# A change to a kernel

A Trainium2 kernel in raw Bass. Each change is traced through the code before it is run; then its result is given, and at the end why.

## The inputs

From the reference program:

~~~python
kernel_name = 'mk_xattn_ffn_d1_seqx_r8_581a45'
~~~

The reference program's inputs, by name, type and shape:

~~~text
x: float32 [16, 128, 256]
ctx_2048: float32 [16, 128, 256]
L0_xattn_theta_w: float32 [64, 128]
L0_xattn_theta_b: float32 [64]
L0_xattn_phi_w: float32 [64, 128]
L0_xattn_phi_b: float32 [64]
L0_xattn_g_w: float32 [64, 128]
L0_xattn_g_b: float32 [64]
L0_xattn_ln_gamma: float32 [64, 256]
L0_xattn_ln_beta: float32 [64, 256]
L0_xattn_out_w: float32 [128, 64]
L0_xattn_out_b: float32 [128]
L0_ffn_Wg: float32 [16, 256]
L0_ffn_W1: float32 [16, 176, 256]
L0_ffn_W3: float32 [16, 176, 256]
L0_ffn_W2: float32 [16, 256, 176]
L0_ffn_Ws1: float32 [352, 256]
L0_ffn_Ws3: float32 [352, 256]
L0_ffn_Ws2: float32 [256, 352]
~~~

## The kernel

This version passes the check below. Parts that the changes do not touch are left out, as marked.

~~~python
from contextlib import ExitStack
import numpy as np
import concourse.bass as bass
from concourse import mybir
ALU = mybir.AluOpType
ACT = mybir.ActivationFunctionType
AX = mybir.AxisListType
F32 = mybir.dt.float32
F16 = mybir.dt.float16
I32 = mybir.dt.int32
U32 = mybir.dt.uint32
P = 128
B = 16
T = 256
L = 64
NE = 16
# ... lines 17 to 21 left out
TOPK = 4
EPS = 1e-5
WS = 64.0
REGION = B * P + P
NT = (B * P * TOPK + NE * (P - 1)) // P + 1
NT += -NT % 8
SLOTS = NE * REGION
# ... lines 29 to 31 left out
WU = W13 + W2
ROW32 = T + 2 * NE
ROW = 2 * ROW32
TOKENS = B * P
COLS = {}
_at = 0
for _n, _w in (("ident", P), ("mean", P), ("lower", NG * NG), ("rank", TOPK * NE), ("carry", 4 * NE),
               ("base", NE), ("first", B), ("pad", 1), ("tau", 1), ("half", NE), ("gamma", 2 * L), ("beta", 2 * L), ("gb", 2 * L),
               ("thw", L), ("phw", L), ("gw", L), ("wg", 2 * NE), ("outw", P), ("thb", 1), ("phb", 1)):
    COLS[_n] = (_at, _at + _w)
    _at += _w
# ... lines 43 to 50 stand in the diff
        def sem(name):
            return stack.enter_context(nc.semaphore(name))
        def span(at, n):
            return slice(at, at + n) if isinstance(at, int) else bass.ds(at, n)
        def wait(eng, s, n):
            if not isinstance(n, int) or n > 0:
                eng.wait_ge(s, n)
# ... lines 58 to 62 left out
        def c(name, rows=P):
            a, b = COLS[name]
            return par[0:rows, a:b]
        small_at = COLS["thw"][0]
        def small(name, part, rows=P):
            a, b = COLS[name]
            return small16[0:rows, part, a - small_at:b - small_at]
        x_all = sb("x_all", [P, B * T])
# ... lines 71 to 76 stand in the diff
        wst2 = sb("wst2", [FC, 2, 2 * T])
        small16 = sb("small16", [P, 2, SMALL], F16)
        xn16 = sb("xn16", [P, 2, 2, T], F16)
        ctx16 = sb("ctx16", [P, 2, 2, T], F16)
        st1 = sb("st1", [P, B, 6])
        mv1 = sb("mv1", [P, B, 2])
# ... lines 83 to 106 left out
        Q = 4
# ... lines 108 to 113 left out
        score = sb("score", [P, Q * NE])
# ... lines 115 to 123 left out
        sel = sb("sel", [P, Q * NE])
        sel16 = sb("sel16", [P, Q * NE], F16)
        cum = sb("cum", [P, Q * NE])
        base = sb("base", [P, NE])
        pad_rows = sb("pad_rows", [P, ROW32])
        slot = sb("slot", [P, Q * NE])
        onek = sb("onek", [P, Q * TOPK * NE])
        slot_f = sb("slot_f", [P, B * TOPK])
        slot_k = sb("slot_k", [P, B * TOPK], U32)
        cnt = sb("cnt", [P, NE])
        cnt_i = sb("cnt_i", [P, NE], I32)
        nt_a = sb("nt_a", [P, NE])
        nt_i = sb("nt_i", [P, NE], I32)
        nt_s = sb("nt_s", [P, NE], I32)
        nt_f = sb("nt_f", [P, NE])
        ntc = sb("ntc", [P, NE])
        ones_e = sb("ones_e", [P, NE])
        full = sb("full", [P, NE])
        before = sb("before", [P, NE])
        te = sb("te", [P, 1])
        first_t = sb("first_t", [P, 1])
# ... lines 145 to 153 stand in the diff
        hT = sb("hT", [FC, 2, 4 * P], F16)
# ... lines 155 to 174 stand in the diff
        ctx_in_s = [sem("ctx_in0"), sem("ctx_in1")]
        par_in, wst_in0, wst_in1 = sem("par_in"), sem("wst_in0"), sem("wst_in1")
        x_in = [sem(f"x_in{i}") for i in range(4)]
        wst_in = [wst_in0, wst_in1]
        names = ("stat_done aggr_done r1_eps r1_done small_hi small_lo base_set xn_ready xhi_ready xlo_ready "
                 "chi_ready clo_ready hrlo_ready xc_ready th_mm ph_mm thph_ready g_mm g_ready s_mm max_ready "
# ... lines 181 to 185 left out
                 "rank one_hot weights_set slots slots_by_rank slots_sum dest_set sel_ready pre_mm pre_read "
                 "slot_ready scattered zero_set counts_ready "
                 "table_v tab_set tab_mm table_ready tails_in out_written acc_v meta_set").split()
        S = {n: sem(n) for n in names}
        part_in = [sem(f"part_in{n}") for n in range(B // CB)]
        acc_done = sem("acc_done")
        FFN = "xt_mm xt_ready up_mm silu_ready h_ready hhi_ready hlo_ready ht_mm hT_ready dn_mm y_ready".split()
        SH = {n: sem(f"sh_{n}") for n in FFN}
        EX = {n: sem(f"ex_{n}") for n in FFN}
        LAG = {"hlo_ready": 3, "hT_ready": 3}
        RS = {n: [sem(f"ex_{n}{m}") for m in range(RING)] for n in LAG}
        def ring_count(name, t, rel=None):
            if isinstance(t, int):
                return 16 * (t // RING + 1) + (16 if t % RING >= RING - LAG[name] else 0)
            m = rel % RING
            return 4 * (t - m) + 16 + (16 if m >= RING - LAG[name] else 0)
        y_out = [sem(f"y_out{m}") for m in range(YR)]
        xt_in = [sem(f"xt_in{m}") for m in range(MR)]
        meta_in = [sem(f"meta_in{m}") for m in range(RING)]
# ... lines 205 to 211 left out
        def pipeline(eng, step, shared_step, between=None):
            between = between or (lambda stage, n: None)
            for s in range(FIRST):
                step(s, s % 4)
                between("A", s)
            with eng.Fori(FIRST, B - 3, 4) as i:
# ... lines 218 to 223 left out
        def shared_units(eng, shared_step, first, last, unroll, between):
            for b in range(first, first + unroll):
                for u in range(2):
                    shared_step(b, u, first, last)
                    between("S", 2 * b + u)
            if first + unroll < last:
                with eng.Fori(first + unroll, last) as b:
                    for u in range(2):
                        shared_step(b, u, first, last)
            for u in range(2):
                shared_step(last, u, first, last)
                between("S", 2 * last + u)
        def tile(s, v, lag, part, count=B):
            if not isinstance(s, int) or 0 <= s - lag < count:
                part(s - lag, (v - lag) % 4)
# ... lines 239 to 245 stand in the diff
                step(s, s, None)
            with eng.Fori(2 * RING, NT - BODY + 1, BODY) as i:
                for v in range(BODY):
                    if v % RING == 0:
                        r = eng.snap(4 * (i + v) + 16)
                    step(i + v, v, r)
            for s in range(NT, NT + lags):
                step(s, s % MR + MR, None)
        def load_four(eng, ap, top):
            _, values = nc.values_load_multi_w_load_instructions(
                ap, engines=(eng.engine,), min_val=0, max_val=top,
                skip_runtime_bounds_check_because="made on the chip from counts of tokens, within the bounds for any input")
            return values
        class TileValues:
            def __init__(self, eng, table, top):
                self.eng, self.table, self.top, self.of = eng, table, top, {}
            def load(self, t, at):
                self.of.update(zip(range(at, at + 4), load_four(self.eng, self.table[0:1, span(t, 4)], self.top)))
        def has(s, lag):
            return not isinstance(s, int) or 0 <= s - lag < NT
        def shared(n, lag, first, last):
            return not isinstance(n, int) or 2 * first <= n - lag < 2 * last
        U, H, Y = [TP, GP], [SP_, PT], [TS, HO]
# ... lines 269 to 272 left out
        def _(sp):
# ... lines 274 to 285 left out
            def load_weights(e, j):
                wait(sp, S["wl_ready"], e - 1)
                sp.dma_start(wst13[:, j, :], w13_in[span(e, 1), :, :].rearrange("a p f -> (a p) f")).then_inc(wst_in[j], 16)
                sp.dma_start(wst2[:, j, :], w2_in[span(e, 1), :, :].rearrange("a p f -> (a p) f")).then_inc(wst_in[j], 16)
            for e in range(2):
                load_weights(e, e)
            with sp.Fori(2, NU - 1, 2) as e:
                load_weights(e, 0)
                load_weights(e + 1, 1)
            sp.wait_ge(S["zero_set"], 1)
            sp.dma_start(scatter_rows[SLOTS:SLOTS + P, :], pad_rows[:, :]).then_inc(S["tails_in"], 16)
            sp.wait_ge(S["counts_ready"], 1)
            for e in range(0, NE, 4):
                counts = load_four(sp, cnt_i[0:1, e:e + 4], TOKENS)
                for j in range(4):
                    sp.dma_start(scatter_rows[bass.ds(counts[j] + (e + j) * REGION, P), :], pad_rows[:, :]).then_inc(S["tails_in"], 16)
            sp.wait_ge(S["tails_in"], 16 * (NE + 1))
            sp.wait_ge(S["scattered"], 16 * B * TOPK)
            sp.wait_ge(S["table_ready"], 1)
            def load_tile(t, m, r):
                if not isinstance(t, int) or t >= MR:
                    sp.wait_ge(EX["up_mm"], t - MR + 1)
                sp.dma_start_transpose(xT[:, m, :, :], scatter_rows[bass.ds(r, P), 0:T].bitcast(F16)).then_inc(xt_in[m], 16)
            for t in range(MR):
                if t % 4 == 0:
                    first = load_four(sp, row_i[:, t:t + 4], SLOTS)
                load_tile(t, t, first[t % 4])
            with sp.Fori(MR, NT - MR + 1, MR) as t:
                for m in range(MR):
                    if m % 4 == 0:
                        first = load_four(sp, row_i[:, span(t + m, 4)], SLOTS)
# ... lines 317 to 323 stand in the diff
                    sp.dma_start(part(n, k).rearrange("p (b t) -> p b t", t=T), rv[k][:, CB * n:CB * n + CB, :]).then_inc(part_in[n], 16)
            for n in range(B // CB):
                sp.wait_ge(acc_done, n + 1)
                sp.dma_start(ov[:, CB * n:CB * n + CB, :],
                             x_all[:, CB * n * T:CB * (n + 1) * T].rearrange("p (b t) -> p b t", t=T)).then_inc(S["out_written"], 16)
            sp.wait_ge(S["out_written"], 16 * B // CB)
        @block.scalar
        def _(act):
            A = nc.scalar.activation
            act.wait_ge(par_in, 32)
            def weights_high(s, u):
                j = u % 2
                act.wait_ge(wst_in[j], 16 * s + 32 - 16 * j)
                A(w[:, span(s * WU, 2 * UP1)], wst13[:, j, :], ACT.Copy, scale=WS)
                A(w[0:FC, span(s * WU + W13, 2 * T)], wst2[:, j, :], ACT.Copy, scale=WS).then_inc(S["wh_ready"], 1)
            def theta_phi(b, u):
# ... lines 340 to 342 left out
                wait(act, S["s_mm"], b - 1)
                A(th[:, j, :], TP[0:L, 0:T], ACT.Identity, bias=c("thb", L), scale=1 / WS)
                A(ph[:, j, :], TP[0:L, T:2 * T], ACT.Identity, bias=c("phb", L), scale=1 / WS).then_inc(S["thph_ready"], 1)
            def exps(b, u):
                j = u % 2
                act.wait_ge(S["max_ready"], b + 1)
                wait(act, S["pt_mm"], b - 1)
                wait(act, S["rs_ready"], b - 1)
                for h in range(2):
                    i = A(p_sb[:, j, h * T:(h + 1) * T], SP_[:, h * T:(h + 1) * T], ACT.Exp,
                          bias=nmax[:, j, h:h + 1], accum_out=psums[:, j, h:h + 1])
                i.then_inc(S["p_ready"], 1)
            def copy_pT(b, u):
                j = u % 2
                act.wait_ge(S["pt_mm"], b + 1)
                wait(act, S["t_mm"], b - 1)
                A(pT[:, j, :], PT, ACT.Copy).then_inc(S["pt_ready"], 1)
            def relu(b, u):
                j = u % 2
                act.wait_ge(S["ht_mm"], b + 1)
                wait(act, S["o_mm"], b - 1)
                A(hr16[0:L, j, 0, :], HO[0:L, 0:T], ACT.Relu).then_inc(S["hr_ready"], 1)
            def high(b, u):
                j = u % 2
                act.wait_ge(S["xn2_ready"], b + 1)
                A(rows_all[:, span(b * ROW, T)], xn2[:, j, :], ACT.Copy).then_inc(S["hi_ready"], 1)
            def normalised_high(b, u):
                act.wait_ge(S["xn_ready"], b + 1)
                wait(act, S["g_mm"], b - 1)
                wait(act, S["ph_mm"], b - 1)
                A(xn16[:, u % 2, 0, :], xn[:, u % 2, :], ACT.Copy).then_inc(S["xhi_ready"], 1)
            def context_high(b, u):
                if isinstance(b, int) and b in (0, 4):
                    act.wait_ge(ctx_in_s[b // 4], 16)
                wait(act, S["th_mm"], b - 1)
                A(ctx16[:, u % 2, 0, :], ctx_all[:, span(b * T, T)], ACT.Copy).then_inc(S["chi_ready"], 1)
            def copy_xT(b, u):
                act.wait_ge(S["xt_mm"], b + 1)
                A(xT_all[:, span(b * 4 * P, 4 * P)], XB16, ACT.Copy).then_inc(S["xt_ready"], 1)
            def route_exp(b0):
                act.wait_ge(S["route_z"], b0 + 4)
                A(qe[:, :], qz[:, :], ACT.Exp).then_inc(S["route_e"], 4)
# ... lines 385 to 395 left out
            def gate(G, n, j):
                act.wait_ge(G["up_mm"], n + 1)
                A(silu[:, j, :], U[j][:, 0:NF], ACT.Silu, scale=1 / WS).then_inc(G["silu_ready"], 1)
            def hidden_high(G, n, j):
                act.wait_ge(G["h_ready"], n + 1)
                wait(act, G["ht_mm"], n - 1)
                A(hh[:, j, 0:NF], hid[:, j, :], ACT.Copy).then_inc(G["hhi_ready"], 1)
            def sstep(b, u, first, last):
                n = 2 * b + u
                if shared(n, 0, first, last):
                    gate(SH, n, u)
                if shared(n, 1, first, last):
                    act.wait_ge(SH["ht_mm"], n)
                    wait(act, SH["dn_mm"], n - 2)
                    A(hT[:, 1 - u, :], H16[1 - u], ACT.Copy).then_inc(SH["hT_ready"], 1)
                if shared(n, 0, first, last):
                    hidden_high(SH, n, u)
            def between(stage, n):
# ... lines 414 to 449 stand in the diff
            expert_pipeline(act, estep)
            shared_units(act, sstep, B1, B, 1, lambda stage, n: None)
        @block.tensor
        def _(pe):
            mm, tr = nc.tensor.matmul, nc.tensor.transpose
# ... lines 455 to 457 left out
            def wparts(to, name, of, rows=P):
                for n, (wpart, part) in enumerate(((0, 0), (0, 1), (1, 0))):
                    i = mm(to, small(name, wpart, rows), of[:, part, :], start=n == 0, stop=n == 2)
                return i
            def theta(b, u):
                pe.wait_ge(S["clo_ready"], b + 1)
                wait(pe, S["thph_ready"], b)
# ... lines 465 to 468 left out
            def project_g(b, u):
                pe.wait_ge(S["xlo_ready"], b + 1)
                wait(pe, S["g_ready"], b)
# ... lines 472 to 476 left out
            def scores(b, u):
                j = u % 2
                pe.wait_ge(S["thph_ready"], b + 1)
                wait(pe, S["p_ready"], b)
# ... lines 481 to 483 left out
            def transpose_p(b, u):
                j = u % 2
                pe.wait_ge(S["p_ready"], b + 1)
                wait(pe, S["pt_ready"], b)
# ... lines 488 to 491 left out
            def attend(b, u):
# ... lines 493 to 495 left out
                wait(pe, S["gmv_done"], b)
# ... lines 497 to 505 left out
            def transpose_h(b, u):
                j = u % 2
                pe.wait_ge(S["hpre_ready"], b + 1)
                wait(pe, S["xr_ready"], b)
# ... lines 510 to 517 left out
            def transpose_rows(b, u):
                pe.wait_ge(S["lo_ready"], b + 1)
                wait(pe, S["xt_ready"], b)
                for k in range(4):
                    i = tr(XB16[:, k * P:(k + 1) * P], rows_all[:, span(b * ROW + k * P, P)], ident16)
                i.then_inc(S["xt_mm"], 1)
            def router(b, u):
                pe.wait_ge(S["xt_ready"], b + 1)
                wait(pe, S["lg_ready"], b)
                if u == AFTER_COUNT % 4 and (not isinstance(b, int) or b >= AFTER_COUNT):
                    pe.wait_ge(S["pre_read"], b - AFTER_COUNT + 4)
                for k in range(4):
                    for w in range(2):
                        i = mm(LB[:, u * NE:(u + 1) * NE], xT_all[:, span((b * 4 + k) * P, P)],
# ... lines 532 to 556 left out
            def up(done, j, xt, wcol):
                for k in range(2):
                    for wpart, part in ((0, 0), (0, 1), (1, 0)):
                        i = mm(U[j][:, 0:UP1], xt(2 * part + k), w[:, span(wcol + (2 * wpart + k) * UP1, UP1)],
# ... lines 561 to 566 left out
            def down(done, j, y, wcol, start, stop):
                for k in range(2):
                    for wpart, part in ((0, 0), (0, 1), (1, 0)):
                        i = mm(y[:, 0:T], hT[:, j, (2 * part + k) * P:(2 * part + k + 1) * P],
                               w[0:FC, span(wcol + W13 + (2 * wpart + k) * T, T)],
                               start=start and k == 0 and (wpart, part) == (0, 0), stop=stop and k == 1 and wpart == 1)
                i.then_inc(done, 1)
            def sstep(b, u, first, last):
# ... lines 575 to 580 left out
                if shared(n, 0, first, last):
                    wait(pe, SH["h_ready"], n - 1)
                    up(SH["up_mm"], u, lambda k: xT_all[:, span((b * 4 + k) * P, P)], u * WU)
                if shared(n, 1, first, last):
                    pe.wait_ge(SH["hlo_ready"], n)
                    wait(pe, SH["hT_ready"], n - 2)
                    transpose_hidden(SH["ht_mm"], 1 - u)
                if shared(n, 2, first, last):
                    if u == 0:
                        wait(pe, SH["y_ready"], b - 1)
                    pe.wait_ge(SH["hT_ready"], n - 1)
                    down(SH["dn_mm"], u, Y[0], u * WU, start=u == 0, stop=u == 1)
            def transpose_table():
                pe.wait_ge(S["tab_set"], 1)
                for n in range(3):
                    i = tr(LB[0:1, 256 + n * NT:256 + (n + 1) * NT], tab[0:NT, n:n + 1], ident[0:NT, 0:NT])
# ... lines 597 to 605 left out
            pe.wait_ge(SH["y_ready"], B1)
            for name in ("xr_ready", "xt_ready", "pre_read"):
                pe.wait_ge(S[name], B)
            weights = TileValues(pe, exp_i, (NU - 1) * WU)
            def estep(s, step_v, r):
                v = step_v % RING
                k = (v + 1) % 2
                def ready(name, lag):
                    t = s - lag
                    pe.wait_ge(RS[name][(v - lag) % RING], ring_count(name, t) if r is None else r)
                if r is not None and step_v == 0 or r is None and s == NT:
                    weights.load(s - 4, step_v - 4)
                if has(s, 0) and step_v % 4 == 0:
                    weights.load(s, step_v)
                if has(s, 3):
                    ready("hlo_ready", 3)
                    transpose_hidden(EX["ht_mm"], k)
                if has(s, 1):
                    m = (step_v - 1) % MR
                    pe.wait_ge(xt_in[m], 2 * (s - 1 - m) + 16)
                    wait(pe, EX["h_ready"], s - 2)
                    up(EX["up_mm"], k, lambda q: xT[:, m, q, :], weights.of[step_v - 1])
                if has(s, 3):
                    ready("hT_ready", 3)
                    if r is None and s >= NT:
                        pe.wait_ge(EX["y_ready"], s - 4)
                    down(EX["dn_mm"], k, Y[k], weights.of[step_v - 3], start=True, stop=True)
            expert_pipeline(pe, estep)
            pe.wait_ge(EX["y_ready"], NT)
            shared_units(pe, sstep, B1, B, 1, lambda stage, n: None)
# ... lines 636 to 642 stand in the diff
                for b in range(4 * n, 4 * n + 4):
                    V.bn_stats(st1[:, b, :], x_all[:, b * T:(b + 1) * T]).then_inc(S["stat_done"], 1)
                for b in range(4 * n, 4 * n + 4):
                    dve.wait_ge(S["stat_done"], b + 1)
                    V.bn_aggr(mv1[:, b, :], st1[:, b, :]).then_inc(S["aggr_done"], 1)
            V.memset(pad_rows[:, :], 0.0).then_inc(S["meta_set"], 1)
            V.memset(hr16[L:L + 1, :, 0, :], 1.0)
            V.memset(hr16[L:L + 1, :, 1, :], 0.0)
            stats1(0)
            dve.wait_ge(par_in, 32)
            for name, lag in LAG.items():
# ... lines 654 to 660 stand in the diff
            dve.wait_ge(S["small_hi"], 1)
            V.scalar_tensor_tensor(small16[:, 1, :], small32, WS, small16[:, 0, :], ALU.mult, ALU.subtract).then_inc(S["small_lo"], 1)
            def normalise(b, u):
                j = u % 2
                if isinstance(b, int) and b in R1_WAITS:
                    dve.wait_ge(S["r1_done"], R1_WAITS[b])
                wait(dve, S["xlo_ready"], b - 1)
                V.tensor_scalar(xn[:, j, :], x_all[:, span(b * T, T)], mv1[:, span(b, 1), 0:1].rearrange("p a c -> p (a c)"),
                                r1[:, span(b, 1)], ALU.subtract, ALU.mult).then_inc(S["xn_ready"], 1)
# ... lines 670 to 672 left out
            def values(b, u):
                j = u % 2
                dve.wait_ge(S["g_mm"], b + 1)
                wait(dve, S["t_mm"], b - 1)
                V.scalar_tensor_tensor(g_sb[:, j, :], GP[:, 0:2 * L], 1 / WS, c("gb"), ALU.mult, ALU.add).then_inc(S["g_ready"], 1)
            def row_max(b, u):
                j = u % 2
                dve.wait_ge(S["s_mm"], b + 1)
                wait(dve, S["p_ready"], b - 1)
# ... lines 682 to 686 left out
            def attended(b, u):
# ... lines 688 to 690 left out
                V.tensor_tensor(tx[:, j, :].rearrange("p (h l) -> p h l", h=2), TS[:, 0:2 * L].rearrange("p (h l) -> p h l", h=2),
                                rsum[:, j, :].unsqueeze(2).broadcast_to([P, 2, L]), ALU.mult).then_inc(S["tx_ready"], 1)
# ... lines 693 to 700 left out
            def latent_moments(b, u):
                j = u % 2
                dve.wait_ge(S["ta_done"], b + 1)
                V.scalar_tensor_tensor(tmv[:, j, 1:2], tmv[:, j, 0:1], tmv[:, j, 0:1], tmv[:, j, 1:2], ALU.mult, ALU.add).then_inc(S["tmv_ready"], 1)
# ... lines 705 to 707 left out
            def latent_var(b, u):
                j = u % 2
                dve.wait_ge(S["gmv_done"], b + 1)
                wait(dve, S["trs_ready"], b - 1)
                V.scalar_tensor_tensor(vneg[:, j:j + 1], gmv[:, j, 0:1], gmv[:, j, 0:1], gmv[:, j, 1:2],
                                       ALU.mult, ALU.subtract).then_inc(S["vneg_ready"], 1)
            def latent_centre(b, u):
                j = u % 2
                V.scalar_tensor_tensor(tx[:, j, :], tx[:, j, :], gmv[:, j, 0:1], c("gamma"), ALU.subtract, ALU.mult).then_inc(S["hc_done"], 1)
            def latent_out(b, u):
# ... lines 718 to 720 left out
                wait(dve, S["ht_mm"], b - 1)
                V.scalar_tensor_tensor(hpre[:, j, :], tx[:, j, :], trs[:, j:j + 1], c("beta"), ALU.mult, ALU.add).then_inc(S["hpre_ready"], 1)
            def residual(b, u):
                dve.wait_ge(S["o_mm"], b + 1)
                dve.wait_ge(S["xc_ready"], b + 1)
                xs = x_all[:, span(b * T, T)]
                V.scalar_tensor_tensor(xs, HO[:, T:2 * T], 1 / WS, xs, ALU.mult, ALU.add).then_inc(S["xr_ready"], 1)
            def stats2(b, u):
                dve.wait_ge(S["xr_ready"], b + 1)
                own_wait(dve)
                V.bn_stats(st2[:, u % 2, :], x_all[:, span(b * T, T)]).then_inc(S["st2_done"], 1)
            def aggr2(b, u):
                dve.wait_ge(S["st2_done"], b + 1)
                wait(dve, S["r2_ready"], b - 1)
                own_wait(dve)
                V.bn_aggr(mv2[:, u % 2, :], st2[:, u % 2, :]).then_inc(S["mv2_ready"], 1)
            def normalise2(b, u):
                j = u % 2
                dve.wait_ge(S["r2_ready"], b + 1)
                wait(dve, S["lo_ready"], b - 1)
                V.tensor_scalar(xn2[:, j, :], x_all[:, span(b * T, T)], mv2[:, j, 0:1], r2[:, j:j + 1],
                                ALU.subtract, ALU.mult).then_inc(S["xn2_ready"], 1)
            def logits(b, u):
                dve.wait_ge(S["l_mm"], b + 1)
                V.tensor_scalar(lg[:, u * NE:(u + 1) * NE], LB[:, u * NE:(u + 1) * NE], 1 / WS, None, ALU.mult).then_inc(S["lg_ready"], 1)
            def weights_low(s, u):
                j = u % 2
                dve.wait_ge(S["wh_ready"], s + 1)
                V.scalar_tensor_tensor(w[:, span(s * WU + 2 * UP1, 2 * UP1)], wst13[:, j, :], WS,
                                       w[:, span(s * WU, 2 * UP1)], ALU.mult, ALU.subtract)
                V.scalar_tensor_tensor(w[0:FC, span(s * WU + W13 + 2 * T, 2 * T)], wst2[:, j, :], WS,
                                       w[0:FC, span(s * WU + W13, 2 * T)], ALU.mult, ALU.subtract).then_inc(S["wl_ready"], 1)
            def bc(a, n):
                return a.unsqueeze(2).broadcast_to([P, a.shape[1], n])
            def by_k(a):
                return rows3(a, NE).unsqueeze(2).broadcast_to([P, Q, TOPK, NE])
            def route_max(b0):
                dve.wait_ge(S["lg_ready"], b0 + 4)
                V.tensor_reduce(qm[:, :], rows3(lg, NE), AX.X, ALU.max).then_inc(S["route_max"], 4)
            def route_less_max(b0):
                dve.wait_ge(S["route_max"], b0 + 4)
                V.tensor_tensor(rows3(qz, NE), rows3(lg, NE), bc(qm[:, :], NE), ALU.subtract).then_inc(S["route_z"], 4)
            def route_sum(b0):
                dve.wait_ge(S["route_e"], b0 + 4)
                V.tensor_reduce(qs[:, :], rows3(qe, NE), AX.X, ALU.add).then_inc(S["route_sum"], 4)
# ... lines 766 to 768 left out
            def route_score(b0):
                dve.wait_ge(S["route_recip"], b0 + 4)
                V.tensor_tensor(rows3(score, NE), rows3(qe, NE), bc(qr[:, :], NE), ALU.mult).then_inc(S["route_score"], 4)
            def group_max(b0):
                dve.wait_ge(S["route_score"], b0 + 4)
                V.tensor_reduce(gmax[:, :], rows3(score, NG), AX.X, ALU.max).then_inc(S["group_max"], 4)
            def group_compare(b0):
                gm = gmax[:, :].rearrange("p (q g) -> p q g", g=NG)
                other = gm.unsqueeze(2).broadcast_to([P, Q, NG, NG])
                own = gm.unsqueeze(3).broadcast_to([P, Q, NG, NG])
# ... lines 779 to 781 left out
            def group_equal(b0):
                e3q = geq[:, :].rearrange("p (q g) -> p q g", q=Q)
                dve.wait_ge(S["group_cmp"], b0 + 4)
                V.tensor_tensor(e3q, e3q, c("lower").unsqueeze(1).broadcast_to([P, Q, NG * NG]), ALU.mult).then_inc(S["group_eq"], 4)
            def group_before(b0):
                dve.wait_ge(S["group_eq"], b0 + 4)
                V.tensor_tensor(gcmp[:, :], gcmp[:, :], geq[:, :], ALU.add).then_inc(S["group_before"], 4)
            def group_rank(b0):
                dve.wait_ge(S["group_before"], b0 + 4)
                V.tensor_reduce(grank[:, :], gcmp[:, :].rearrange("p (g h) -> p g h", h=NG), AX.X, ALU.add).then_inc(S["group_rank"], 4)
            def group_choose(b0):
                dve.wait_ge(S["group_rank"], b0 + 4)
                V.tensor_scalar(gsel[:, :], grank[:, :], float(TOPG), None, ALU.is_lt)
                V.tensor_scalar(gsub[:, :], grank[:, :], float(TOPG), -1.0, ALU.is_lt, ALU.add).then_inc(S["group_chosen"], 4)
            def mask_mult(b0):
                dve.wait_ge(S["group_chosen"], b0 + 4)
                V.tensor_tensor(rows3(masked, NG), rows3(score, NG), bc(gsel[:, :], NG), ALU.mult).then_inc(S["mask_mult"], 4)
            def mask_add(b0):
                dve.wait_ge(S["mask_mult"], b0 + 4)
                V.tensor_tensor(rows3(masked, NG), rows3(masked, NG), bc(gsub[:, :], NG), ALU.add).then_inc(S["masked"], 4)
# ... lines 802 to 807 left out
            def top_four(b0):
                dve.wait_ge(S["top_values"], b0 + 4)
                V.memset(rows3(top8, 8)[:, :, TOPK:8], -1.0).then_inc(S["top_four"], 4)
# ... lines 811 to 819 left out
            def chosen(b0):
                dve.wait_ge(S["chosen_diff"], b0 + 4)
                V.tensor_scalar(sel16[:, :], repl[:, :], 2.0, None, ALU.is_ge).then_inc(S["sel_ready"], 4)
                V.tensor_scalar(sel[:, :], repl[:, :], 2.0, None, ALU.is_ge).then_inc(S["chosen"], 4)
            def rank_scan(b0):
                dve.wait_ge(S["chosen"], b0 + 4)
                V.tensor_tensor_scan(cum[:, :], c("carry"), sel[:, :], 0.0, ALU.mult, ALU.add).then_inc(S["rank_scan"], 4)
            def rank_mask(b0):
                dve.wait_ge(S["rank_scan"], b0 + 4)
                V.tensor_tensor(cum[:, :], cum[:, :], sel[:, :], ALU.mult).then_inc(S["rank"], 4)
            def rank_one_hot(b0):
                dve.wait_ge(S["rank"], b0 + 4)
                V.tensor_tensor(onek[:, :].rearrange("p (q k e) -> p q k e", q=Q, k=TOPK), by_k(cum),
                                c("rank").rearrange("p (k e) -> p k e", k=TOPK).unsqueeze(1).broadcast_to([P, Q, TOPK, NE]),
# ... lines 834 to 843 stand in the diff
                V.tensor_tensor(rows3(slot, NE), LB[:, 64:64 + Q * NE].rearrange("p (q e) -> p q e", e=NE),
                                base[:, :].unsqueeze(1).broadcast_to([P, Q, NE]), ALU.add).then_inc(S["slots"], 4)
                dve.wait_ge(S["slots"], b0 + 4)
                V.tensor_tensor(base[:, :], base[:, :], LB[:, 128:128 + NE], ALU.add).then_inc(S["pre_read"], 4)
            def slots_by_rank(b0):
                dve.wait_ge(S["slots"], b0 + 4)
                dve.wait_ge(S["one_hot"], b0 + 4)
                V.tensor_tensor(onek[:, :].rearrange("p (q k e) -> p q k e", q=Q, k=TOPK),
                                onek[:, :].rearrange("p (q k e) -> p q k e", q=Q, k=TOPK), by_k(slot), ALU.mult).then_inc(S["slots_by_rank"], 4)
            def slots_sum(b0):
                dve.wait_ge(S["slots_by_rank"], b0 + 4)
                V.tensor_reduce(slot_f[:, span(b0 * TOPK, Q * TOPK)], onek[:, :].rearrange("p (q e) -> p q e", e=NE),
                                AX.X, ALU.add).then_inc(S["slots_sum"], 4)
            def slots_out(b0):
                dve.wait_ge(S["slots_sum"], b0 + 4)
                V.tensor_copy(slot_k[:, span(b0 * TOPK, Q * TOPK)], slot_f[:, span(b0 * TOPK, Q * TOPK)]).then_inc(S["slot_ready"], 4)
# ... lines 860 to 906 left out
            def hidden(G, n, j):
                dve.wait_ge(G["silu_ready"], n + 1)
                V.scalar_tensor_tensor(hid[:, j, :], U[j][:, NF:UP1], 1 / WS, silu[:, j, :], ALU.mult, ALU.mult).then_inc(G["h_ready"], 1)
            def hidden_low(G, n, j, done, by):
                dve.wait_ge(G["hhi_ready"], n + 1)
                V.tensor_tensor(hh[:, j, NF:2 * NF], hid[:, j, :], hh[:, j, 0:NF], ALU.subtract).then_inc(done, by)
            tv = [0]
            def link(i):
                tv[0] += 1
                i.then_inc(S["table_v"], 1)
                dve.wait_ge(S["table_v"], tv[0])
# ... lines 918 to 920 left out
            def count_tiles():
                V.memset(ones_e[:, :], 1.0)
                link(V.scalar_tensor_tensor(nt_i[:, :], base[:, :], float(P - 1), c("base"), ALU.add, ALU.subtract))
                link(V.tensor_scalar(nt_s[:, :], nt_i[:, :], P.bit_length() - 1, None, ALU.logical_shift_right))
                link(V.tensor_copy(nt_f[:, :], nt_s[:, :]))
                link(V.tensor_tensor_scan(ntc[:, :], ones_e[:, :], nt_f[:, :], 0.0, ALU.mult, ALU.add))
            def tile_expert():
                V.tensor_scalar(full[:, :], ntc[:, :], c("tau"), None, ALU.is_le)
                link(V.scalar_tensor_tensor(before[:, :], ntc[:, :], c("tau"), ntc[:, :], ALU.is_le, ALU.mult))
                V.tensor_reduce(te[:, :], full[:, :], AX.X, ALU.add)
                link(V.tensor_reduce(first_t[:, :], before[:, :], AX.X, ALU.max))
# ... lines 932 to 941 stand in the diff
            b0 = B - Q
            def between(stage, n):
                if stage == "A":
                    if n < 3:
                        stats1(n + 1)
# ... lines 947 to 987 left out
            def sstep(b, u, first, last):
                n = 2 * b + u
                if shared(n, 0, first, last):
                    hidden(SH, n, u)
                if isinstance(b, int) and first == 0:
                    between("S", n)
                if shared(n, 0, first, last):
                    hidden_low(SH, n, u, SH["hlo_ready"], 1)
                if u == 1 and shared(n, 2, first, last):
                    dve.wait_ge(SH["dn_mm"], n - 1)
                    xs = x_all[:, span((b - 1) * T, T)]
                    V.scalar_tensor_tensor(xs, Y[0][:, 0:T], 1 / WS, xs, ALU.mult, ALU.add).then_inc(SH["y_ready"], 1)
            pipeline(dve, step, sstep, lambda stage, n: stage in ("A", "R") and between(stage, n))
            def estep(s, step_v, r):
                v = step_v % RING
                k = (v + 1) % 2
                if has(s, 3):
                    dve.wait_ge(EX["ht_mm"], s - 2)
                    wait(dve, EX["dn_mm"], s - 4)
                    V.tensor_copy(hT[:, k, :], H16[k]).then_inc(RS["hT_ready"][(v - 3) % RING], 16)
                if has(s, 2):
                    hidden_low(EX, s - 2, v % 2, RS["hlo_ready"][(v - 2) % RING], 16)
                if has(s, 1):
                    hidden(EX, s - 1, k)
            expert_pipeline(dve, estep)
            def add_part(n, k):
                xs = x_all[:, CB * n * T:CB * (n + 1) * T]
                if k == 0:
                    dve.wait_ge(part_in[n], 16 * TOPK)
                else:
                    dve.wait_ge(S["acc_v"], n * (TOPK - 1) + k)
                V.scalar_tensor_tensor(xs, part(n, k), 1 / WS, xs, ALU.mult, ALU.add).then_inc(*((S["acc_v"], 1) if k < TOPK - 1 else (acc_done, 1)))
            def adds(stage, n):
                if 2 * B1 + 5 <= n < 2 * B:
                    add_part((n - 2 * B1 - 5) // TOPK, (n - 2 * B1 - 5) % TOPK)
            shared_units(dve, sstep, B1, B, B - B1, adds)
            dve.wait_ge(SH["y_ready"], B)
            for n in range(B // CB):
                for k in range(TOPK):
                    if n * TOPK + k >= 2 * (B - B1) - 5:
                        add_part(n, k)
        @block.gpsimd
        def _(pool):
            G = nc.gpsimd
            pool.wait_ge(par_in, 32)
            def rstd1(n):
                rs = r1[:, 4 * n:4 * n + 4]
                pool.wait_ge(S["aggr_done"], 4 * n + 4)
                G.tensor_scalar(rs, mv1[:, 4 * n:4 * n + 4, 1:2].rearrange("p b c -> p (b c)"), EPS, None, ALU.add).then_inc(S["r1_eps"], 1)
                pool.wait_ge(S["r1_eps"], n + 1)
                G.tensor_tensor(rs, rs, c("half")[:, 0:4], ALU.pow).then_inc(S["r1_done"], 1)
            rstd1(0)
            half = c("half")[:, 0:1]
            def add_context(b, u):
# ... lines 1042 to 1045 left out
                G.tensor_tensor(xs, xs, ctx_all[:, b * T:(b + 1) * T], ALU.add).then_inc(S["xc_ready"], 1)
            def context_low(b, u):
                pool.wait_ge(S["chi_ready"], b + 1)
                G.tensor_tensor(ctx16[:, u % 2, 1, :], ctx_all[:, b * T:(b + 1) * T], ctx16[:, u % 2, 0, :], ALU.subtract).then_inc(S["clo_ready"], 1)
            def latent_rstd(b, u):
                j = u % 2
                pool.wait_ge(S["vneg_ready"], b + 1)
                wait(pool, S["hpre_ready"], b - 1)
                G.tensor_scalar(vpos[:, j:j + 1], vneg[:, j:j + 1], -1.0, EPS, ALU.mult, ALU.add).then_inc(S["v_done"], 1)
                pool.wait_ge(S["v_done"], b + 1)
                G.tensor_tensor(trs[:, j:j + 1], vpos[:, j:j + 1], half, ALU.pow).then_inc(S["trs_ready"], 1)
            def rstd2(b, u):
                j = u % 2
                pool.wait_ge(S["mv2_ready"], b + 1)
                wait(pool, S["xn2_ready"], b - 1)
                G.tensor_scalar(v2[:, j:j + 1], mv2[:, j, 1:2], EPS, None, ALU.add).then_inc(S["v2_done"], 1)
                pool.wait_ge(S["v2_done"], b + 1)
                G.tensor_tensor(r2[:, j:j + 1], v2[:, j:j + 1], half, ALU.pow).then_inc(S["r2_ready"], 1)
            def normalised_low(b, u):
                pool.wait_ge(S["xhi_ready"], b + 1)
                G.tensor_tensor(xn16[:, u % 2, 1, :], xn[:, u % 2, :], xn16[:, u % 2, 0, :], ALU.subtract).then_inc(S["xlo_ready"], 1)
            def low(b, u):
                pool.wait_ge(S["hi_ready"], b + 1)
                G.tensor_tensor(rows_all[:, b * ROW + T:b * ROW + 2 * T], xn2[:, u % 2, :], rows_all[:, b * ROW:b * ROW + T],
                                ALU.subtract).then_inc(S["lo_ready"], 1)
            def scatter_to(k):
                def part(b, u):
                    if u == 0:
                        pool.wait_ge(S["slot_ready"], b + 4)
                        pool.wait_ge(S["weights_set"], b + 4)
                        pool.wait_ge(S["dest_set"], b + 4)
                    G.indirect_dma_start(scatter_rows, bass.IndirectOffsetOnAxis(ap=slot_k[:, b * TOPK + k:b * TOPK + k + 1], axis=0),
                                         rows32[:, b * ROW32:(b + 1) * ROW32], None).then_inc(S["scattered"], 16)
                return part
            scatter = [scatter_to(k) for k in range(TOPK)]
# ... lines 1081 to 1090 left out
                tile(s, v, 11, scatter[3])
            for s in range(B + POOL_LAG):
                step(s, s % 4)
                if 1 <= s <= 3:
                    rstd1(s)
# ... lines 1096 to 1107 stand in the diff
    tile = lambda a: np.broadcast_to(np.asarray(a, np.float32).reshape(1, -1), (P, np.asarray(a).size))
    g = np.arange(NG)
    return {
        "ident": np.eye(P, dtype=np.float32),
        "mean": np.full((P, P), 1.0 / P, np.float32),
        "lower": tile(g[None, :] < g[:, None]),
# ... lines 1114 to 1121 stand in the diff
def kernel(x, ctx_2048, L0_xattn_theta_w, L0_xattn_theta_b, L0_xattn_phi_w, L0_xattn_phi_b, L0_xattn_g_w,
           L0_xattn_g_b, L0_xattn_ln_gamma, L0_xattn_ln_beta, L0_xattn_out_w, L0_xattn_out_b, L0_ffn_Wg,
           L0_ffn_W1, L0_ffn_W3, L0_ffn_W2, L0_ffn_Ws1, L0_ffn_Ws3, L0_ffn_Ws2):
    import concourse.bacc as bacc
    from concourse.bass_utils import run_bass_kernel_spmd
    f = lambda a: np.asarray(a)
    consts, halves = constants()
    def rows(a):
        full = np.zeros((P, a.shape[1]), np.float32)
# ... lines 1131 to 1133 left out
    consts.update({
        "gamma": latent(L0_xattn_ln_gamma), "beta": latent(L0_xattn_ln_beta),
        "gb": np.broadcast_to(np.tile(f(L0_xattn_g_b), 2), (P, 2 * L)),
        "thw": f(L0_xattn_theta_w).T, "phw": f(L0_xattn_phi_w).T, "gw": f(L0_xattn_g_w).T,
        "wg": f(L0_ffn_Wg).T.reshape(2, P, NE).transpose(1, 0, 2).reshape(P, 2 * NE),
        "outw": rows(np.concatenate([f(L0_xattn_out_w).T, f(L0_xattn_out_b).reshape(1, P)])),
        "thb": rows(f(L0_xattn_theta_b).reshape(L, 1)), "phb": rows(f(L0_xattn_phi_b).reshape(L, 1)),
    })
    params = np.concatenate([consts[n] for n in COLS], 1)
    assert params.shape == (P, NCOLS)
    w1 = np.concatenate([f(L0_ffn_Ws1).reshape(2, NF, T), f(L0_ffn_W1)])
    w3 = np.concatenate([f(L0_ffn_Ws3).reshape(2, NF, T), f(L0_ffn_W3)])
    w2 = np.concatenate([f(L0_ffn_Ws2).reshape(T, 2, NF).transpose(1, 0, 2), f(L0_ffn_W2)])
    w13 = np.concatenate([w1, w3], 1).transpose(0, 2, 1).reshape(NU, 2, P, UP1).transpose(0, 2, 1, 3).reshape(NU, P, 2 * UP1)
# ... lines 1148 to 1150 left out
    arrays = {n: np.ascontiguousarray(a) for n, a in arrays.items()}
    nc = bacc.Bacc("TRN2", target_bir_lowering=False, num_devices=1)
    args = [nc.dram_tensor(n, a.shape, mybir.dt.from_np(a.dtype), kind="ExternalInput").ap() for n, a in arrays.items()]
    out = nc.dram_tensor("out_dram", (B, P, T), F32, kind="ExternalOutput").ap()
# ... lines 1155 to 1157 left out
~~~

## The check

Each version is built for the chip and then run in the instruction-level simulator with its race detector on. The run must end, and the outputs must be finite and agree with the reference within bounds. A version can fail by a data race, a semaphore race, a deadlock, NaN or inf, wrong values, a read of memory that it has not written, or a refusal by the build. The simulator fills memory that was never written with NaN and refuses most reads of bytes that still belong to an earlier tile. The race detector takes semaphore waits and drains, with what follows from them, as order. Queue order serves between TensorE's matmuls and transposes, except in the row-tile case below; on another engine it does not order a compute instruction's write after an earlier compute instruction's read, whatever the distance. It also counts as data races, when nothing orders them, two engines on one PSUM bank and 32-partition quadrant, reads included; two matmuls from different row tiles of one tiling mode into one bank and quadrant; and two Pool instructions in which different Q7 cores both read or both write the same 16 partitions, the cores being counted from each operand's start partition. A wait on an engine's compute instruction covers its earlier compute instructions. Most reads of SBUF or PSUM bytes last written under another tensor's name are refused, padding included.

## Change 1, to the kernel above

~~~diff
--- before.py
+++ after.py
@@ -43,8 +43,8 @@
 NCOLS = _at
 SMALL = COLS["outw"][1] - COLS["thw"][0]
 def build(nc, x, ctx_in, params, halves, w13_in, w2_in, out):
-    scatter_rows = nc.dram_tensor("slot_rows", (SLOTS + P, ROW32), F32, kind="Internal").ap()
-    ranked = nc.dram_tensor("ranked", (TOPK * TOKENS + P, T), F32, kind="Internal").ap()
+    scatter_rows = nc.dram_tensor("slot_rows", (SLOTS + P + 1, ROW32), F32, kind="Internal").ap()
+    ranked = nc.dram_tensor("ranked", ((TOPK + 1) * TOKENS + P, T), F32, kind="Internal").ap()
     with ExitStack() as stack:
         def sb(name, shape, dt=F32):
             return stack.enter_context(nc.sbuf_tensor(name, shape, dt))
@@ -71,6 +71,8 @@
         ctx_all = sb("ctx_all", [P, B * T])
         rows32 = sb("rows_all", [P, B * ROW32])
         rows_all = rows32[:, :].bitcast(F16)
+        def tails(of, n):
+            return of.rearrange("p (b c) -> p b c", c=ROW32)[:, :, T:ROW32].rearrange("p b (e two) -> p b e two", two=2)[:, :, :, n]
         xT_all = sb("xT_all", [P, B * 4 * P], F16)
         w = sb("w", [P, NU * WU], F16)
         wst13 = sb("wst13", [P, 2, 2 * UP1])
@@ -145,9 +147,11 @@
         used = sb("used", [P, 1])
         in_expert = sb("in_expert", [P, 1])
         in_rows = sb("in_rows", [P, 1])
+        exp_f = sb("exp_f", [P, 1])
+        pair_at = sb("pair_at", [P, 1])
         tab = sb("tab", [P, 3])
         tab_i = sb("tab_i", [1, 3 * NT], I32)
-        row_i, exp_e, exp_i = (tab_i[:, n * NT:(n + 1) * NT] for n in range(3))
+        row_i, pair_i, exp_i = (tab_i[:, n * NT:(n + 1) * NT] for n in range(3))
         silu = sb("silu", [P, 2, NF])
         hid = sb("hid", [P, 2, NF])
         hh = sb("hh", [P, 2, 2 * NF], F16)
@@ -155,20 +159,20 @@
         RING = 4
         YR = 4
         MR = 8
-        META = 2 * NE
         _at = [0]
         def reuse(n):
             _at[0] += n
             assert _at[0] <= B * T
             return ctx_all[:, _at[0] - n:_at[0]]
-        meta = reuse(MR * META)
+        meta = reuse(MR * 2)
         xT = reuse(MR * 2 * P).bitcast(F16).rearrange("p (j k t) -> p j k t", j=MR, k=4)
         y_sb = reuse(YR * T).rearrange("p (j c) -> p j c", j=YR)
         CB = 4
         def part(n, k):
             at = 2 * WU + (n * TOPK + k) * 2 * CB * T
             return w[:, at:at + 2 * CB * T].bitcast(F32)
-        idx = sb("idx", [P, YR], U32)
+        def pair(m):
+            return meta[:, 2 * m:2 * m + 1], meta[:, 2 * m + 1:2 * m + 2].bitcast(U32)
         bank = [stack.enter_context(nc.psum_tensor(f"bank{i}", [P, 512], F32)) for i in range(8)]
         TP, GP, SP_, PT, TS, HO, XB, LB = [b[:, :] for b in bank]
         XB16 = XB.bitcast(F16)[:, 0:4 * P]
@@ -239,7 +243,7 @@
         def group(s, v, lag, part):
             if (v - lag) % 4 == 0 and (not isinstance(s, int) or 0 <= s - lag < B - 4):
                 part(s - lag)
-        BODY = 6 * RING
+        BODY = MR
         assert (NT - 2 * RING) % BODY == 0 and BODY % MR == 0 and NT % MR == 0 and 2 * RING == MR
         def expert_pipeline(eng, step, lags=3):
             for s in range(2 * RING):
@@ -317,7 +321,7 @@
                     load_tile(t + m, m, first[m % 4])
             for m in range(YR):
                 sp.wait_ge(y_out[m], 16 * NT // YR)
-            rv = ranked[0:TOPK * TOKENS, :].rearrange("(k b p) t -> k p b t", k=TOPK, p=P)
+            rv = ranked[TOKENS:(TOPK + 1) * TOKENS, :].rearrange("(k b p) t -> k p b t", k=TOPK, p=P)
             ov = out.rearrange("b p t -> p b t")
             for n in range(B // CB):
                 for k in range(TOPK):
@@ -414,36 +418,30 @@
                 if stage == "R":
                     route_exp(B - Q)
             pipeline(act, step, sstep, between)
-            experts = TileValues(act, exp_e, NE - 1)
-            rows = TileValues(act, row_i, SLOTS)
-            def load_meta(t, step_v):
+            flat = scatter_rows.rearrange("r c -> (r c)")
+            pairs = TileValues(act, pair_i, SLOTS * ROW32 + T + 2 * NE)
+            def load_pair(step_v):
                 m = step_v % MR
-                wait(act, EX["y_ready"], t - MR + 1)
-                act.dma_start(meta[:, m * META:(m + 1) * META], scatter_rows[bass.ds(rows.of[step_v], P), T:ROW32]).then_inc(meta_in[m % RING], 16)
+                at = flat[bass.ds(pairs.of[step_v], P * ROW32)].rearrange("(p c) -> p c", c=ROW32)
+                act.dma_start(meta[:, 2 * m:2 * m + 2], at[:, 0:2]).then_inc(meta_in[m % RING], 16)
             def estep(s, step_v, r):
                 v = step_v % RING
                 k = (v + 1) % 2
-                if r is not None and step_v == 0 or r is None and s == NT:
-                    experts.load(s - 4, step_v - 4)
-                if has(s, 0) and step_v % 4 == 0:
-                    rows.load(s, step_v)
-                if has(s, 0):
-                    load_meta(s, step_v)
-                if has(s, 3) and (step_v - 3) % 4 == 0:
-                    experts.load(s - 3, step_v - 3)
                 if has(s, 1):
                     gate(EX, s - 1, k)
+                if has(s, 0) and step_v % 4 == 0:
+                    pairs.load(s, step_v)
                 if has(s, 1):
                     hidden_high(EX, s - 1, k)
                 if has(s, 3):
                     t = s - 3
-                    m, at = (step_v - 3) % YR, (step_v - 3) % MR * META
-                    e = experts.of[step_v - 3]
+                    m = (step_v - 3) % YR
                     wait(act, y_out[m], 4 * (t - m))
                     act.wait_ge(meta_in[m], 4 * (t - m) + 16)
-                    A(idx[:, m:m + 1], meta[:, span(e + (at + NE), 1)], ACT.Copy)
                     act.wait_ge(EX["dn_mm"], t + 1)
-                    A(y_sb[:, m, :], Y[k][:, 0:T], ACT.Copy, scale=meta[:, span(e + at, 1)]).then_inc(EX["y_ready"], 1)
+                    A(y_sb[:, m, :], Y[k][:, 0:T], ACT.Copy, scale=pair((step_v - 3) % MR)[0]).then_inc(EX["y_ready"], 1)
+                if has(s, 0):
+                    load_pair(step_v)
             act.wait_ge(S["tails_in"], 16 * (NE + 1))
             act.wait_ge(S["scattered"], 16 * B * TOPK)
             act.wait_ge(S["table_ready"], 1)
@@ -636,7 +634,6 @@
         @block.vector
         def _(dve):
             V = nc.vector
-            rows3d = rows32[:, :].rearrange("p (b c) -> p b c", c=ROW32)
             rows3 = lambda a, n: a[:, :].rearrange("p (q e) -> p q e", e=n)
             def stats1(n):
                 dve.wait_ge(x_in[n], 16)
@@ -654,7 +651,7 @@
                 for m in range(RING - lag, RING):
                     dve.sem_inc(RS[name][m], 16)
             dve.wait_ge(S["meta_set"], 1)
-            V.tensor_copy(pad_rows[:, T + NE:ROW32], c("pad").broadcast_to([P, NE])).then_inc(S["zero_set"], 1)
+            V.tensor_copy(tails(pad_rows[:, :].bitcast(I32), 1), c("pad").unsqueeze(2).broadcast_to([P, 1, NE])).then_inc(S["zero_set"], 1)
             small32 = par[:, small_at:small_at + SMALL]
             V.tensor_scalar(small16[:, 0, :], small32, WS, None, ALU.mult).then_inc(S["small_hi"], 1)
             V.tensor_copy(base[:, :], c("base")).then_inc(S["base_set"], 1)
@@ -834,10 +831,10 @@
                                 ALU.is_equal).then_inc(S["one_hot"], 4)
             def token_weights(b0):
                 dve.wait_ge(S["chosen"], b0 + 4)
-                V.tensor_tensor(rows3d[:, span(b0, Q), T:T + NE], rows3(score, NE), rows3(sel, NE), ALU.mult).then_inc(S["weights_set"], 4)
+                V.tensor_tensor(tails(rows32[:, :], 0)[:, span(b0, Q), :], rows3(score, NE), rows3(sel, NE), ALU.mult).then_inc(S["weights_set"], 4)
             def destinations(b0):
                 dve.wait_ge(S["rank"], b0 + 4)
-                V.scalar_tensor_tensor(rows3d[:, span(b0, Q), T + NE:T + 2 * NE], rows3(cum, NE), float(TOKENS),
+                V.scalar_tensor_tensor(tails(rows32[:, :].bitcast(I32), 1)[:, span(b0, Q), :], rows3(cum, NE), float(TOKENS),
                                        bc(c("first")[:, span(b0, Q)], NE), ALU.mult, ALU.add).then_inc(S["dest_set"], 4)
             def slots(b0):
                 dve.wait_ge(S["pre_mm"], b0 + 4)
@@ -932,10 +929,12 @@
             def tile_row():
                 V.tensor_scalar(used[:, :], te[:, :], float(NE), None, ALU.is_lt)
                 link(V.tensor_scalar(in_expert[:, :], first_t[:, :], c("tau"), -float(P), ALU.subtract, ALU.mult))
-                V.tensor_tensor(tab[:, 1:2], te[:, :], used[:, :], ALU.mult)
+                V.tensor_tensor(exp_f[:, :], te[:, :], used[:, :], ALU.mult)
                 link(V.tensor_tensor(in_rows[:, :], in_expert[:, :], used[:, :], ALU.mult))
-                V.tensor_scalar(tab[:, 2:3], tab[:, 1:2], float(WU), float(2 * WU), ALU.mult, ALU.add)
-                V.scalar_tensor_tensor(tab[:, 0:1], te[:, :], float(REGION), in_rows[:, :], ALU.mult, ALU.add).then_inc(S["tab_set"], 1)
+                V.tensor_scalar(tab[:, 2:3], exp_f[:, :], float(WU), float(2 * WU), ALU.mult, ALU.add)
+                V.tensor_scalar(pair_at[:, :], exp_f[:, :], 2.0, float(T), ALU.mult, ALU.add)
+                link(V.scalar_tensor_tensor(tab[:, 0:1], te[:, :], float(REGION), in_rows[:, :], ALU.mult, ALU.add))
+                V.scalar_tensor_tensor(tab[:, 1:2], tab[:, 0:1], float(ROW32), pair_at[:, :], ALU.mult, ALU.add).then_inc(S["tab_set"], 1)
             def tile_table():
                 dve.wait_ge(S["tab_mm"], 1)
                 V.tensor_copy(tab_i[:, :], LB[0:1, 256:256 + 3 * NT]).then_inc(S["table_ready"], 1)
@@ -1096,12 +1095,12 @@
             def place_tile(t, m):
                 pool.wait_ge(EX["y_ready"], t + 1)
                 own_wait(pool)
-                G.indirect_dma_start(ranked, bass.IndirectOffsetOnAxis(ap=idx[:, m:m + 1], axis=0),
-                                     y_sb[:, m, :], None, bounds_check=TOPK * TOKENS - 1, oob_is_err=False).then_inc(y_out[m], 16)
-            for t in range(YR):
+                G.indirect_dma_start(ranked, bass.IndirectOffsetOnAxis(ap=pair(m)[1], axis=0),
+                                     y_sb[:, m % YR, :], None, bounds_check=(TOPK + 1) * TOKENS - 1, oob_is_err=False).then_inc(y_out[m % YR], 16)
+            for t in range(MR):
                 place_tile(t, t)
-            with pool.Fori(YR, NT - YR + 1, YR) as t:
-                for m in range(YR):
+            with pool.Fori(MR, NT - MR + 1, MR) as t:
+                for m in range(MR):
                     place_tile(t + m, m)
 def constants():
     k = np.arange(P)
@@ -1114,8 +1113,8 @@
         "rank": tile(np.repeat(np.arange(1, TOPK + 1), NE)),
         "carry": tile(np.tile(np.arange(NE) > 0, 4)),
         "base": tile(np.arange(NE) * REGION),
-        "first": (k[:, None] + P * np.arange(B)[None, :] - TOKENS).astype(np.float32),
-        "pad": (TOPK * TOKENS + k[:, None]).astype(np.float32),
+        "first": (k[:, None] + P * np.arange(B)[None, :]).astype(np.float32),
+        "pad": ((TOPK + 1) * TOKENS + k[:, None]).astype(np.float32),
         "tau": k[:, None].astype(np.float32),
         "half": np.full((P, NE), -0.5, np.float32),
     }, np.concatenate([np.eye(P), k[:, None] < k[None, :], np.ones((P, P))], 1).astype(np.float16)
~~~

### Trace

1. The diff, in order.
- `scatter_rows` gains one row; `ranked` gains TOKENS rows.
- `tails(of, n)` is a new view of the 32 tail words of each row, as 16 (even, odd) pairs.
- New tensors `exp_f` and `pair_at`; `exp_e` becomes `pair_i`; `idx` goes, replaced by `pair(m)` inside `meta`.
- `meta` shrinks to 2 words per tile, so `xT` and `y_sb` move within `ctx_all`.
- `BODY` goes from 24 to 8.
- `rv` starts at row TOKENS.
- ACT drops the expert and row loads, the `idx` copy and the wait on `y_ready` in `load_meta`; `load_pair` runs at the end of a step.
- DVE writes pads, weights and destinations through `tails`, the integers as I32; `tile_row` makes a flat element offset.
- Pool indexes from `meta` and unrolls by 8; `first` and `pad` rise by TOKENS.

2. Sizes. NT = (8192 + 2032)//128 + 1 = 80, already a multiple of 8. `(NT - 2 * RING) % BODY` = 72 % 8 = 0, and the other parts of the assert hold. `Fori(8, 73, 8)` runs i = 8, 16, ..., 72 and ends with tile 79; the epilogue runs s = 80, 81, 82 with step_v = 8, 9, 10.

3. Does the shorter body break a table of values or a ring count? PE at step_v 0 loads keys -4..-1, then 0..3 and 4..7. `weights.of[step_v - 3]` asks for -3, -2, -1, 0, ..., 4, and `step_v - 1` for -1..6. At s = 80 keys 4..7 are loaded, and 7, 5, 6, 7 are asked. `r` = 4(i + v) + 16 is taken at each v % 4 == 0. For a group starting at 8, tile 5 on ring 1 wants 16·(1+1)+16 = 48, and r = 48. Body length does not enter; all indices are modulo 4 or 8.

4. Is the offset exact and in range? REGION = 2176, SLOTS = 34816, ROW32 = 288. A tile gives row·288 + 2e + 256. The largest is an unused tile: te = 16, used = 0, row 34816, offset 10,027,264, below 2^24, so fp32 holds it exactly. The Trainium skill's PSUM page says a transpose writes the input dtype uncast, so it arrives in `LB` unchanged; three columns of 80 end at word 496 of 512. The bound given to the load is SLOTS·288 + 288; adding the slice P·288 gives (34816 + 129)·288, exactly the enlarged tensor. Only columns 0:2 of each 288 are read, words 256 + 2e and 257 + 2e of rows row..row+127, so the unwritten extra row is not touched.

5. Order inside `tile_row`. `exp_f` is written without a link, but the next linked instruction, `in_rows`, is waited for, and that wait covers earlier DVE work. `tab[:, 2:3]` and `pair_at` read `exp_f` after it. `tab[:, 0:1]` is linked, so the last instruction reads `tab[:, 0:1]` and `pair_at` after completion, and carries `tab_set`. PE waits for `tab_set` before reading all three columns.

6. Tail layout. `tails` of `rows32` is [P, 16, 16], strides 288 and 2, starting at word 256 + n. Weights fill the even words, destinations the odd ones: all 32 tail words written, none twice. Pool waits for `weights_set` and `dest_set` before scattering. `pad_rows` gets [P, 1, NE] from `c("pad").unsqueeze(2)`, same shape, after `meta_set`; its even words stay zero from the memset. The I32 outputs are DVE conversions of integers up to 10367 in SBUF, which is legal. DMA moves bits uncast, since each side is F32.

7. Destinations. Rank k in 1..4 gives k·2048 + token, 2048..10239. `rv` reads rows 2048..10239 as four blocks of 2048, so rank 1 is block 0. Pads are 10240 + p, above the bound 10239, and are dropped. Rank 0 now gives 0..2047, within bounds: could such a row be placed? A tile in region e holds only tokens that chose e, then pads, and the pair read is that of e; rank 0 is never fetched. Unused tiles read the 128 pad rows at SLOTS, with offset of expert 0, pad value again.

8. Overwriting a `meta` slot: the wait `EX["y_ready"], t - MR + 1` is gone, and the slot now also feeds Pool's indirect DMA. `load_pair` for tile s writes slot s % 8, last used by tile s - 8. The y block at step s - 1 has t = s - 4 and executes `wait(act, y_out[m], 4 * (t - m))`, which counts every placement on that ring before t, so tile s - 8 is done. First case, s = 8: step 7 has t = 4, m = 0, waits for 16, placement of tile 0. Middle, s = 40: step 39, t = 36, m = 0, waits for 144, nine placements, tiles 0..32. Last, s = 79: step 78, t = 75, m = 3, waits for 288, eighteen placements, tiles 3..71. The placement itself follows `y_ready`, hence ACT's scale read. The removed order is therefore implied by the stronger `y_out` wait.

9. Semaphores with DMAs in flight. `meta_in[m % RING]`: tile t is issued at the end of step t, waited at step t + 3 for 4(t - m) + 16, and t + 4 is issued later; never two in flight on one semaphore. `y_out[m % YR]`: placing t + 4 needs `y_ready` t + 5, produced after ACT waited for placement t. Final count is 20·16 = 320 per semaphore, what SP waits for.

10. Who makes the index visible to Pool? ACT waits for `meta_in` in full before the A that increments `y_ready`, and Pool waits `y_ready` t + 1 before using `pair(m)[1]`. Pool's ranges 0..7 and 8..79 place each tile once; `y_sb[:, m % YR, :]` matches ACT's `(step_v - 3) % YR`.

11. Moved regions. `meta` is words 0..15 of `ctx_all`, `xT` 16..2063, `y_sb` 2064..3087, below 4096. `xT` starts 64 bytes into the tensor, a multiple of the 32 bytes that DMA transpose wants. All stay under the name `ctx_all`. Each first read follows a write: `meta` by DMA, `xT` by DMA, `y_sb` by ACT. ACT's loop still starts behind `tails_in`, `scattered` and `table_ready`.

12. Could ACT's new order block? At s = 0 it loads the pair; at s = 1 the gate needs `up_mm`, which inside PE's loop needs only `xT` and weights. The y step s = 7 needs placement of tile 0, whose `y_ready` came at s = 3. `pairs.of[step_v]` is loaded at step_v 0 and 4 of the same body. No cycle appears.

13. Other users of the dropped names, if any, would lie in left-out lines, on which nothing can be said. The riskiest new access is the DMA into `meta` over a slot that Pool's indirect DMA reads; `wait(act, y_out[m], 4 * (t - m))` one step earlier closes it. The offset arithmetic is exact and in bounds. The forecast is a pass.

Verdict before the run: it passes the check (chance of passing: 85 in 100).

### Result

The version passed the check. It also gave the right result on a Trainium2 chip.

## Why change 1 passed

A near version produced NaN or inf:

~~~text
NonfiniteError: rows_all has 1536 nan elements, 4.166666666666666%
~~~

From that version to this one:

~~~diff
--- before.py
+++ after.py
@@ -45,5 +45,5 @@
 def build(nc, x, ctx_in, params, halves, w13_in, w2_in, out):
     scatter_rows = nc.dram_tensor("slot_rows", (SLOTS + P + 1, ROW32), F32, kind="Internal").ap()
-    ranked = nc.dram_tensor("ranked", (TOPK * TOKENS + P, T), F32, kind="Internal").ap()
+    ranked = nc.dram_tensor("ranked", ((TOPK + 1) * TOKENS + P, T), F32, kind="Internal").ap()
     with ExitStack() as stack:
         def sb(name, shape, dt=F32):
@@ -322,5 +322,5 @@
             for m in range(YR):
                 sp.wait_ge(y_out[m], 16 * NT // YR)
-            rv = ranked[0:TOPK * TOKENS, :].rearrange("(k b p) t -> k p b t", k=TOPK, p=P)
+            rv = ranked[TOKENS:(TOPK + 1) * TOKENS, :].rearrange("(k b p) t -> k p b t", k=TOPK, p=P)
             ov = out.rearrange("b p t -> p b t")
             for n in range(B // CB):
@@ -1097,5 +1097,5 @@
                 own_wait(pool)
                 G.indirect_dma_start(ranked, bass.IndirectOffsetOnAxis(ap=pair(m)[1], axis=0),
-                                     y_sb[:, m % YR, :], None, bounds_check=TOPK * TOKENS - 1, oob_is_err=False).then_inc(y_out[m % YR], 16)
+                                     y_sb[:, m % YR, :], None, bounds_check=(TOPK + 1) * TOKENS - 1, oob_is_err=False).then_inc(y_out[m % YR], 16)
             for t in range(MR):
                 place_tile(t, t)
@@ -1114,6 +1114,6 @@
         "carry": tile(np.tile(np.arange(NE) > 0, 4)),
         "base": tile(np.arange(NE) * REGION),
-        "first": (k[:, None] + P * np.arange(B)[None, :] - TOKENS).astype(np.float32),
-        "pad": (TOPK * TOKENS + k[:, None]).astype(np.float32),
+        "first": (k[:, None] + P * np.arange(B)[None, :]).astype(np.float32),
+        "pad": ((TOPK + 1) * TOKENS + k[:, None]).astype(np.float32),
         "tau": k[:, None].astype(np.float32),
         "half": np.full((P, NE), -0.5, np.float32),
~~~

The easiest place to break is a row word holding an integer that is later read as a float. `destinations` writes rank times `float(TOKENS)` plus `first` through an I32 view of `rows32`, and Pool's scatter then reads `rows32[:, b * ROW32:(b + 1) * ROW32]` as F32.

A token has 16 destinations, of which 12 belong to experts it did not choose, with rank 0. With `first` as `k[:, None] + P * np.arange(B)[None, :]`, those words are 0 to 2047. Chosen ones reach 10239 and pads 10367. As fp32 bits these are zero or small subnormals, all finite.

The near version subtracted `TOKENS`, so rank 0 gave -2048 to -1. Those int32 patterns, 0xFFFFF800 to 0xFFFFFFFF, have every exponent bit set and a nonzero mantissa: each is a NaN. The message counts 1536 in `rows_all`: 128 partitions times 12 unchosen experts, and 1536 / 36864 is 4.1667%, with 36864 = 128 × 288, one scattered block. The reader is likely the scatter; the message does not name it.

The deciding rule, integer words must be finite when viewed as F32, comes from the message and the code's views. The slot reuse in `meta` stays ordered by `wait(act, y_out[m], 4 * (t - m))`.

The trace in hindsight. The forecast was right. Step 8 decided it for ordering: the `y_out` wait one step earlier covers the dropped `y_ready` wait, and its 16, 144 and 288 recount correctly. Steps 6 and 7 came near the real risk, noting that bits move uncast and that rank 0 gives 0..2047, but asked only whether such a row is placed, not whether its bits are finite when read as F32. Step 13 leaves other users of the dropped names to left-out lines; the result settles that, with the offset bounds of step 4 and the moved regions of step 11.

To carry over. When integers are stored in words that a DMA later reads as fp32, check the bit pattern of every value written, including entries never used downstream: small negative int32 values read as NaN, small non-negative ones as finite.
